# A change to a kernel

A Trainium2 kernel in raw Bass. Each change is traced through the code before it is run; then its result is given, and at the end why.

## The inputs

From the reference program:

~~~python
kernel_name = 'mk_audio_tower_d1_tok_audfeat256_r4_a49ae5'
~~~

The reference program's inputs, by name, type and shape:

~~~text
x: float32 [32, 4, 250]
L0_tok_W1: float32 [64, 4]
L0_tok_b1: float32 [64]
L0_tok_W2: float32 [64, 64]
L0_tok_b2: float32 [64]
L0_tok_W3: float32 [64, 4]
L0_tok_b3: float32 [64]
L0_tok_W4: float32 [64, 64]
L0_tok_b4: float32 [64]
L0_attn_e: float32 [4, 512, 64]
L0_attn_p: float32 [512, 64]
L0_attn_ln_scale: float32 [64]
L0_attn_W_q: float32 [8, 64, 64]
L0_attn_W_k: float32 [8, 64, 64]
L0_attn_W_v: float32 [8, 64, 64]
L0_attn_W_o: float32 [64, 512]
L0_attn_gamma: float32 [1, 8, 1, 1]
L0_ffn_gate_w: float32 [64, 16]
L0_ffn_gate_b: float32 [16]
L0_ffn_w1: float32 [16, 64, 128]
L0_ffn_b1: float32 [16, 128]
L0_ffn_w2: float32 [16, 128, 64]
L0_ffn_b2: float32 [16, 64]
L0_ffn_gamma: float32 [64]
L0_ffn_beta: float32 [64]
~~~

## The kernel

This version passes the check below. Parts that the changes do not touch are left out, as marked.

~~~python
from contextlib import ExitStack
import numpy as np
import concourse.bass as bass
from concourse import mybir
ALU = mybir.AluOpType
ACT = mybir.ActivationFunctionType
AX = mybir.AxisListType
F32 = mybir.dt.float32
F32R = mybir.dt.float32r
BF16 = mybir.dt.bfloat16
ds = bass.ds
B, D_IN, L = 32, 4, 250
D = 64
H = 8
E = 16
F = 128
G = 16
R = 128 // E
STEPS = 8
T = L // 2
PAIRS = B // 2
C = 2 * L
CH = 4
NCHUNK = PAIRS * CH
LANES = 4
ROUNDS = 2
LP = PAIRS // (ROUNDS * LANES)
EPS = 1e-5
BIG = 3.0e38
PARTS = 3
XROWS = PARTS * PARTS * D_IN
AROWS = XROWS + PARTS
HALF = 64
XK = HALF + AROWS
ONES2 = 1.0019378662109375
Q_ROW, ONE_ROW, K_ROW, S_ROWS = 64, 80, 96, 112
C_IDENT = 0
C_W1, C_W2, C_MS1, C_MS2 = 128, 129, 130, 131
C_IND = 132
C_II = C_IND + H
C_COLS = C_II + D
def constants():
# ... lines 43 to 53 left out
    c[:, C_II:C_II + D] = np.tile(np.eye(D), (2, 1))
# ... lines 55 to 58 left out
def build(nc, cst, xin, xparts, acws, w24, wqT, wkT, wvT, woT, wq, wk, gam, lns,
          gw, gb, w1, b1, w2, b2, fg, fb, out):
    with ExitStack() as ctx:
        def sb(name, shape, dt=F32):
            return ctx.enter_context(nc.sbuf_tensor(name, shape, dt))
        def sem(name):
            return ctx.enter_context(nc.semaphore(name))
        def f32(ap):
            return ap.bitcast(F32)
        bank = [ctx.enter_context(nc.psum_tensor(f"bank{i}", [128, 512], F32)) for i in range(8)]
# ... lines 69 to 72 left out
        gam_sb, lns_sb = sb("gam_sb", [128, H]), sb("lns_sb", [T, D])
        gw_sb, gb_sb = sb("gw_sb", [D, E]), sb("gb_sb", [T, E])
        b1_sb, nb1 = sb("b1_sb", [128, G]), sb("nb1", [128, G])
        w1_sb, w2_sb = sb("w1_sb", [128, G, 128]), sb("w2_sb", [128, G, D])
# ... lines 77 to 96 left out
        qkw = sb("qkw", [T, CH, S_ROWS])
        lg = sb("lg", [T, 8, CH, E])
        top = sb("top", [T, 12, CH])
        desc = sb("desc", [T, E])
        wtok = sb("wtok", [T, CH, E, R])
# ... lines 102 to 106 left out
        def phase(*tensors):
            with ExitStack() as scope:
                return [[scope.enter_context(nc.sbuf_tensor(f"{name}{j}", shape, dt)) for j in range(n)]
                        for name, n, shape, dt in tensors]
# ... lines 111 to 153 left out
        b_y, b_f, b_half, b_res = sem("b_y"), sem("b_f"), sem("b_half"), sem("b_res")
        c_ln, c_hn, c_xt, c_s1, c_lg, c_gate, c_e, c_wt, c_wbs = (
            sem(n) for n in ("c_ln", "c_hn", "c_xt", "c_s1", "c_lg", "c_gate", "c_e", "c_wt", "c_wbs"))
        c_up, c_relu, c_gated, c_gatep, c_dn = (sem(n) for n in ("c_up", "c_relu", "c_gated", "c_gatep", "c_dn"))
        c_inv, c_yz, c_yl, c_yh, c_y, c_f, c_yt, c_fin, c_gres, c_pout, c_out, c_half = (
            sem(n) for n in ("c_inv", "c_yz", "c_yl", "c_yh", "c_y", "c_f", "c_yt", "c_fin", "c_gres", "c_pout", "c_out", "c_half"))
        def full(t):
            return t[tuple(slice(None) for _ in t.shape)]
        def gate_count(p, n):
            first = min(n, 13) + max(0, n - 16)
            return n if p == 0 else GATE + (p - 1) * (GATE - 3) + first
        def wait(eng, s, value):
            if not (isinstance(value, int) and value <= 0):
                eng.wait_ge(s, value)
        W_LOADS = [(wqv_sb[0:64, :, :], wqT), (wko_sb[0:64, :, :], wkT),
                   (wqv_sb[64:128, :, :], wvT), (wko_sb[64:128, :, :], woT)]
        S_LOADS = [(c_sb, cst), (acws_sb, acws)]
        A_LOADS = [(w24_sb, w24), (gam_sb, gam)]
        B_LOADS = [(wraw[:, 0, :], wq), (wraw[:, 1, :], wk), (lns_sb, lns), (gw_sb, gw), (gb_sb, gb),
                   (w1_sb, w1), (b1_sb, b1), (w2_sb, w2), (b2raw, b2), (fg_sb, fg), (fb_sb, fb)]
        def steps(step, first):
            for p in range(first, PAIRS + 2):
                step(p, p % 2, 0 <= p - 2, 0 <= p - 1 < PAIRS, p < PAIRS, p + 1 < PAIRS)
        def first_step(p):
            return p == 1
        def lane_step(t):
            return t % LANES, t // LANES
        def units_at(t):
            return [(k, s) for k, (at, s) in enumerate(FIRST_UNITS) if at == t]
        def lane_out(j):
            return bank[2 * j + 1][0:T, :].rearrange("p (c a d) -> p a c d", c=CH, a=2)
        def tokens_a(j, i):
            return h_all[:, 2 * LANES * CH * i:2 * LANES * CH * (i + 1), :]\
                .rearrange("p (a k c) d -> p a k c d", a=2, k=LANES)[:, :, j, :, :]
        def is_g(k):
            return k >= 8 and k % 2 == 0
        def score_bank(n):
            return bank[(6, 5, 7)[n % 3]]
        def unit_bank(k):
            return bank[2 + UNIT_BANKS[UNIT_ORDER.index(k)]]
        def ev_count(p, k):
            return 16 * p + (k if p == 0 else UNIT_ORDER.index(k)) + 1
        def units(v):
            return UNIT_ORDER[slice(0, 0) if v == 0 else slice(3 * (v - 1), 3 * v) if v < 3 else slice(2 * v, 2 * v + 2)]
        def valid(q):
            return 0 <= q < PAIRS
        def wait_read(eng, q, g):
            n_act = sum(k <= g for k in ACT_GROUPS)
            if g in ACT_GROUPS:
                wait(eng, c_relu, len(ACT_GROUPS) * q + n_act)
            else:
                wait(eng, c_gated, (G - len(ACT_GROUPS)) * q + g + 1 - n_act)
        def wait_gated(eng, q, g):
            if g in ACT_GROUPS:
                wait(eng, c_gatep, len(ACT_GROUPS) * q + sum(k <= g for k in ACT_GROUPS))
            else:
                wait_read(eng, q, g)
        def up_bank(g):
            return bank[4 + g % 4]
        def replicate(eng, dst, half, rev, p0, n, s, d0):
            cols = slice(p0 * C, (p0 + n) * C)
            src = xparts[rev, :, :].rearrange("p (d c) -> (p d) c", d=D_IN)[:, cols]
            eng.dma_start(dst[half:half + XROWS, d0 * C:(d0 + n) * C],
                          src.unsqueeze(1).to_broadcast([PARTS * D_IN, PARTS, n * C])).then_inc(s, 16)
        def replicas(eng, i, halves):
            for half in halves:
                replicate(eng, xa, half, 1 if half else 0, 2 * LANES * i, 2 * LANES, a_xa[i], 2 * LANES * i)
            for half in halves:
                replicate(eng, xw, half, 0 if half else 1, 2 * LANES * i + LANES, LANES, a_xw[i], LANES * i)
        def wait_scratch(eng):
            eng.wait_ge(a_scr, 16 * PARTS)
            eng.wait_ge(s_prepg, PREP_GX)
            eng.wait_ge(a_ones, 1)
        def spread_count(p):
            return 32 + 64 * p
        def wait_spread(eng, p, u):
            if u >= 2:
                eng.wait_ge(b_dup[u - 2], spread_count(p))
            elif p > 1:
                eng.wait_ge(b_dup[u + 2], spread_count(p - 1))
        def wait_low(eng, p, u):
            if u >= 2:
                eng.wait_ge(b_low[u - 2], 32 * p)
            elif p > 1:
                eng.wait_ge(b_low[u + 2], 32 * (p - 1))
        block = ctx.enter_context(nc.Block())
        @block.sync
        def _(sp):
# ... lines 242 to 247 left out
            for i in range(ROUNDS):
                replicas(sp, i, (0, HALF) if i else (0,))
                if i == 0:
                    for dst, src in B_LOADS:
                        sp.dma_start(full(dst), full(src)).then_inc(ld_b, 16)
            def spread(p, j, u):
                sp.wait_ge(b_ev, ev_count(p, 8 + 2 * u))
                wait(sp, b_sc, 16 * (p - 1))
                for a in range(2):
                    for rows in (slice(0, 64), slice(64, 128)):
                        sp.dma_start(f32(m1[j][rows, 2 * u + a, :]), f32(mtop[u % 2][64 * a:64 * a + 64, :]))\
                            .then_inc(b_dup[u], 16)
                sp.wait_ge(b_gl, 4 * p + u + 1)
                for a in range(2):
                    sp.dma_start(f32(m2[j][0:64, 2 * u + a, :]), f32(mlow[u % 2][64 * a:64 * a + 64, :]))\
                        .then_inc(b_low[u], 16)
            def duplicate(p, j, u):
                if p > 0:
                    spread(p, j, u)
                    return
                sp.wait_ge(b_ev, 16 * p + 9 + 2 * u)
                for a in range(2):
                    sp.dma_start(f32(m1[j][64 - 64 * a:128 - 64 * a, 2 * u + a, :]),
                                 f32(m1[j][64 * a:64 * a + 64, 2 * u + a, :])).then_inc(b_dup[u], 16)
            def step_b(p, j, old2, old, new, ln):
                if new:
                    duplicate(p, j, 0)
                    duplicate(p, j, 1)
                    sp.wait_ge(b_s2, p + 1)
                    wait(sp, b_sc, 16 * (p - 1))
                    for k in range(2):
                        sp.dma_start(f32(m2[j][ONE_ROW + k:ONE_ROW + k + 1, :, :]),
                                     f32(s2[j][Q_ROW + k * H:Q_ROW + (k + 1) * H, :])).then_inc(b_row, 16)
                    duplicate(p, j, 2)
                    duplicate(p, j, 3)
            steps(step_b, 0)
            for i in range(PAIRS):
                if i < PAIRS - 1:
                    sp.wait_ge(c_pout, i + 1)
                else:
                    sp.wait_ge(c_last, 1)
                src = res if i < PAIRS - 1 else res_last
                sp.dma_start(out[ds(i * 2, 2), :, :].rearrange("b (k t) d -> t (b k) d", k=2), src[:, :, :])\
                    .then_inc(c_out, 16)
            sp.wait_ge(c_out, 16 * PAIRS)
        @block.gpsimd
        def _(gp):
            count = [0]
            def done(ins):
                count[0] += 1
                ins.then_inc(s_prepg, 1)
                gp.wait_ge(s_prepg, count[0])
# ... lines 300 to 316 left out
            done(gp.memset(qkw[:, :, ONE_ROW:ONE_ROW + 2], 1.0))
            done(gp.iota(lg[:, 7, 0, :].bitcast(mybir.dt.int32), [[-1, E]], base=E, channel_multiplier=0))
            done(gp.tensor_copy(desc[:, :], lg[:, 7, 0, :].bitcast(mybir.dt.int32)))
            gp.wait_ge(ld_s, 16 * len(S_LOADS))
            gp.wait_ge(ld_b, 16 * len(B_LOADS))
            for j in range(2):
                done(gp.tensor_copy(m2[j][K_ROW:S_ROWS, :, :],
                                    c_sb[K_ROW:S_ROWS, C_IND:C_IND + H].unsqueeze(2).to_broadcast([2 * H, H, C])))
            gp.wait_ge(s_prep, PREP_W)
            for q, src in ((0, 0), (1, 1), (2, 3)):
                done(gp.tensor_copy(wqku_hi[:, q, :], wraw[:, src, :]))
            done(gp.tensor_copy(wg_hi[:, :], wraw[:, 2, :]))
            for q, src in ((0, 0), (1, 1), (2, 3)):
                done(gp.tensor_tensor(wqku_lo[:, q, :], wraw[:, src, :], f32(wqku_hi[:, q, :]), ALU.subtract))
            done(gp.tensor_tensor(wg_lo[:, :], wraw[:, 2, :], f32(wg_hi[:, :]), ALU.subtract))
            done(gp.tensor_scalar(nb1[:, :], b1_sb[:, :], -1.0, None, ALU.mult))
            done(gp.tensor_copy(b1m[:, :], b1_sb[:, :]))
            for g in ACT_GROUPS:
                done(gp.memset(b1m[:, g:g + 1], 0.0))
            done(gp.tensor_tensor(b2p[:, :, :], w2_sb[:, :, :], b1m[:, :].unsqueeze(2).to_broadcast([128, G, D]), ALU.mult))
            for n in (8, 4, 2, 1):
                done(gp.tensor_tensor(b2p[:, 0:n, :], b2p[:, 0:n, :], b2p[:, n:2 * n, :], ALU.add))
            done(gp.tensor_scalar(b2f[:, :], b2raw[:, :], 1.0 / R, None, ALU.mult))
            done(gp.tensor_tensor(b2f[:, :], b2f[:, :], b2p[:, 0, :], ALU.add))
            assert count[0] == PREP_G
            lns4 = lns_sb[:, :].unsqueeze(1).unsqueeze(1).to_broadcast([T, CH, 2, D])
            gneg4 = gneg[0:T, :].unsqueeze(1).unsqueeze(1).to_broadcast([T, CH, 2, H])
            def wide(t):
                return t.unsqueeze(2).to_broadcast([T, CH, D])
            def centred(p, s_out):
                gp.tensor_tensor(hc[:, :, :], h_all[:, ds(p * CH, CH), :], wide(aggr[:, :, 0]), ALU.subtract)\
                    .then_inc(s_out, 1)
            def b_scales(p):
# ... lines 350 to 365 left out
            def b_tokens(p):
                gp.wait_ge(b_inv, 7 * p + 7)
                centred(p, b_hc)
                gp.wait_ge(b_hc, p + 1)
                gp.tensor_tensor(z[:, :, :], hc[:, :, :], wide(inv[:, 6, :]), ALU.mult).then_inc(b_z, 1)
                gp.wait_ge(b_z, p + 1)
                wait(gp, b_xt, p)
                gp.tensor_tensor(xn[:, :, :, :], z[:, :, :].unsqueeze(2).to_broadcast([T, CH, 2, D]),
                                 lns4, ALU.mult).then_inc(b_xn, 1)
            def step_b(p, j, old2, old, new, ln):
# ... lines 376 to 380 left out
                if new:
# ... lines 382 to 389 left out
                    gp.tensor_tensor(
                        qkw[:, :, Q_ROW:Q_ROW + 2 * H].rearrange("p c (a h) -> p c a h", a=2),
                        qk[:, :, 0, :].unsqueeze(2).to_broadcast([T, CH, 2, H]), gneg4, ALU.mult).then_inc(b_qkw, 1)
                    gp.tensor_tensor(
                        qkw[:, :, K_ROW:K_ROW + 2 * H].rearrange("p c (a h) -> p c a h", a=2),
                        qk[:, :, 1, :].unsqueeze(2).to_broadcast([T, CH, 2, H]), gneg4, ALU.mult).then_inc(b_qkw, 1)
                if ln:
                    if p == 0:
# ... lines 398 to 418 left out
            def gate_group(q, g):
                n = len(ACT_GROUPS) * q + ACT_GROUPS.index(g)
                gp.wait_ge(c_relu, n + 1)
                gp.wait_ge(c_wbs, q + 1)
                wait(gp, c_dn, 8 * q + g // 2 - 3)
                gp.tensor_tensor(gated[g % 8][:, :], relu_sb[n % 3][:, :], wb[q % 2][:, :], ALU.mult).then_inc(c_gatep, 1)
            def c_total(q):
                gp.wait_ge(c_yl, q + 1)
                gp.wait_ge(c_yh, q + 1)
                wait(gp, c_f, q)
                gp.tensor_tensor(y_moe[:, :], y_low[:, :], y_high[:, :], ALU.add).then_inc(c_y, 1)
            def c_result(q, n):
                if n == 0:
                    gp.wait_ge(c_yz, q + 1)
                    gp.tensor_tensor(yz[:, 1, :, :], yz[:, 0, :, :], fg_sb[:, :].unsqueeze(1).to_broadcast([T, CH, D]),
                                     ALU.mult).then_inc(c_gres, 1)
                else:
                    gp.wait_ge(c_gres, 2 * q + 1)
                    gp.tensor_tensor(yz[:, 2, :, :], yz[:, 1, :, :], fb_sb[:, :].unsqueeze(1).to_broadcast([T, CH, D]),
                                     ALU.add).then_inc(c_gres, 1)
                    gp.wait_ge(c_gres, 2 * q + 2)
# ... lines 440 to 442 left out
            def step_c(p):
                if p < PAIRS + 2:
                    c_scales(p + 1)
                if p == PAIRS:
                    gp.wait_ge(b_res, PAIRS)
                    gp.tensor_tensor(h_fb[:, :, :], h_all[:, (PAIRS - 1) * CH:PAIRS * CH, :],
                                     fb_sb[:, :].unsqueeze(1).to_broadcast([T, CH, D]), ALU.add).then_inc(c_hfb, 1)
                for n, g in enumerate(ACT_GROUPS):
                    if valid(p - 1):
# ... lines 452 to 461 left out
        def _(act):
            for dst, src in S_LOADS:
                act.dma_start(full(dst), full(src)).then_inc(ld_s, 16)
            for dst, src in W_LOADS:
                act.dma_start(full(dst), full(src)).then_inc(ld_w, 16)
            for dst, src in A_LOADS:
                act.dma_start(full(dst), full(src)).then_inc(ld_a, 16)
            act.wait_ge(a_table, 1)
            act.activation(spare2[:, :], spare[:, :], ACT.Relu)
            wait_scratch(act)
            replicas(act, 0, (HALF,))
            def evac(j, i, k):
                act.wait_ge(a_mm[j], i * STEPS + k + 1)
                ps = bank[2 * j][:, 0:C].rearrange("p (b l) -> p b l", b=2)
                if k < STEPS - 1:
                    act.activation(st_a[j][:, :, 1:L + 1], ps, ACT.Relu).then_inc(a_sa[j], 1)
                else:
                    wait(act, a_c[j], i)
                    act.activation(sh0[j][0:64, :, 1:L], ps[0:64, :, 0:L - 1], ACT.Relu)
                    act.activation(sh1[j][64:128, :, 0:L - 1], ps[64:128, :, L - 2::-1], ACT.Relu)\
                        .then_inc(a_sa[j], 1)
# ... lines 483 to 497 left out
            def round_b(p, j):
                act.wait_ge(b_xt, p + 1)
                wait(act, b_s1, p)
                act.activation(rnd1[:, :], bank[0][:, 0:C], ACT.Copy).then_inc(b_rnd, 1)
                wait(act, b_sc, 16 * (p - 1))
                act.activation(s2[j][0:64, :], bank[0][0:64, 0:C], ACT.Copy).then_inc(b_rnd, 1)
            def round_rows(p):
                act.wait_ge(b_qt, p + 1)
                wait(act, b_s2, p)
                act.activation(rnd2[64:S_ROWS, :], bank[0][64:S_ROWS, 0:C], ACT.Copy).then_inc(b_rnd2, 1)
            def unit(p, j, k, src):
                act.wait_ge(b_pj, ev_count(p, k))
                if is_g(k) and p > 0:
                    u = (k - 8) // 2
                    wait_spread(act, p, u)
                    act.wait_ge(b_gl, 4 * p + u - 1)
                    act.activation(mtop[u % 2][:, :], src[:, 0:C], ACT.Copy).then_inc(b_ev, 1)
                elif is_g(k):
                    for a in range(2):
                        last = act.activation(m1[j][64 * a:64 * a + 64, k - 8 + a, :],
                                              src[64 * a:64 * a + 64, 0:C], ACT.Copy)
                    last.then_inc(b_ev, 1)
                elif k < 8:
                    wait(act, b_sum, 8 * p + k - 1)
                    act.activation(sq[k % 2][:, :, :], src[0:T, :].rearrange("p (h d) -> p h d", h=H), ACT.Square)\
                        .then_inc(b_ev, 1)
                else:
                    wait(act, b_pv, 8 * (p - 1))
                    act.activation(u_sb[j][:, (k - 8) // 2, :], src[0:T, :], ACT.Copy).then_inc(b_ev, 1)
            def first_pair(t):
                if t == FIRST_TOKENS:
                    act.wait_ge(s_prepg, PREP_G)
                    act.wait_ge(b_xt, 1)
                    act.activation(rnd1[:, :], bank[0][:, 0:C], ACT.Copy).then_inc(b_rnd, 1)
                    act.wait_ge(b_rnd, 1)
                    act.activation(s2[0][0:64, :], f32(rnd1[0:64, :]), ACT.Copy).then_inc(b_rnd, 1)
                for k, s in units_at(t):
                    unit(0, 0, k, bank[2 * lane_step(s)[0]])
                if t == FIRST_ROWS:
                    round_rows(0)
# ... lines 538 to 540 left out
            def evac_y(p, b):
                act.wait_ge(b_pv, 8 * p + 4 * b + 4)
                wait(act, b_f, p)
                act.activation(y_att[b][:, :], bank[1][:, 0:L], ACT.Copy).then_inc(b_y, 1)
            def step_b(p, j, old2, old, new, ln):
                def exps(v, c):
                    n = 2 * v + c
                    n += 16 * (p - 1)
                    act.wait_ge(b_sc, n + 1)
                    wait(act, b_pv, 8 * (p - 1) + v + 1 - PROBS)
                    act.activation(prob[(8 * (p - 1) + v) % PROBS][:, :, c, :], score_bank(n)[0:T, 0:C].rearrange("p (h l) -> p h l", h=2),
                                   ACT.Exp).then_inc(b_exp, 1)
# ... lines 553 to 572 left out
            def start_c(v):
                if v == 0:
                    normed(0)
                if v == 1:
                    tokens_c(0)
                if v == 5:
                    gate_weights(0)
                if v == 6:
                    normed(1)
                if v == 7:
                    tokens_c(1)
                    token_weights(0)
            def step_b_tail(p, j, old2, old, new, ln):
                if p == PAIRS + 1:
                    evac_y(p - 2, 1)
                else:
                    step_b(p, j, old2, old, new, ln)
            def tokens_c(q):
                act.wait_ge(c_xt, q + 1)
                if q < 2:
                    act.wait_ge(b_dup[q + 2], spread_count(PAIRS - 1))
                act.activation(cs1[q % 3][:, :], bank[2][:, 0:C], ACT.Copy).then_inc(c_s1, 1)
            def normed(q):
                act.wait_ge(c_inv, 3 * q + 3)
                wait(act, c_xt, q)
                wait(act, c_half, q - 3)
                for c in range(CH):
                    last = act.activation(cxn[q % 4][:, c, :, :], h_all[:, q * CH + c, :].unsqueeze(1).to_broadcast([T, 2, D]),
                                          ACT.Identity, bias=cnb[:, 0, c:c + 1], scale=cinv[:, 0, c:c + 1])
                last.then_inc(c_hn, 1)
            def result(q):
                act.wait_ge(c_inv, 3 * (q + 4) + 3)
                wait(act, c_gres, 2 * q - 1)
                for c in range(CH):
                    last = act.activation(yz[:, 0, c, :], yt[:, c, :], ACT.Identity, bias=cnb[:, 1, c:c + 1],
                                          scale=cinv[:, 1, c:c + 1])
                last.then_inc(c_yz, 1)
            def gate_weights(p):
                act.wait_ge(c_gate, gate_count(p, GATE_D))
                if p == 0:
                    act.activation(top[:, 7, :], top[:, 6, :], ACT.Exp).then_inc(c_e, 1)
                else:
                    act.activation(top[:, 9, :], top[:, 6, :], ACT.Sigmoid, scale=-1.0)
                    act.activation(top[:, 10, :], top[:, 6, :], ACT.Sigmoid).then_inc(c_e, 1)
            def token_weights(p):
                act.wait_ge(c_wt, p + 1)
                wait(act, c_gated, (G - len(ACT_GROUPS)) * (p - 1))
                wait(act, c_gatep, len(ACT_GROUPS) * (p - 1))
                act.activation(wb[p % 2][:, :], bank[3][:, 0:C], ACT.Copy).then_inc(c_wbs, 1)
            def slot_c(p, v):
                q = p - 1
                if v == 3 and valid(p - 2):
                    act.wait_ge(c_dn, 8 * (p - 2) + 8)
                    wait(act, c_y, p - 2)
                    act.activation(y_low[:, :], bank[0][:, 0:C], ACT.Copy).then_inc(c_yl, 1)
                    if p - 2 < PAIRS - 1:
                        act.activation(y_high[:, :], bank[1][:, 0:C], ACT.Copy).then_inc(c_yh, 1)
                if v == 4 and valid(p):
                    gate_weights(p)
                for g in (2 * v, 2 * v + 1):
                    if valid(q) and g in ACT_GROUPS:
                        n = len(ACT_GROUPS) * q + ACT_GROUPS.index(g)
                        act.wait_ge(c_up, 8 * q + v + 1)
                        wait(act, c_gatep, n - 2)
                        act.activation(relu_sb[n % 3][:, :], up_bank(g)[:, 0:C], ACT.Relu, bias=b1_sb[:, g:g + 1])\
                            .then_inc(c_relu, 1)
                if v == 1 and valid(p + 1):
                    normed(p + 1)
                if v == 5 and 0 <= p - 3 < PAIRS - 1:
                    result(p - 3)
                if v == 3 and valid(p + 1):
                    tokens_c(p + 1)
                if v == 6 and valid(p):
                    token_weights(p)
# ... lines 647 to 651 left out
        def _(dve):
            count = [0]
            def done(ins):
                count[0] += 1
                ins.then_inc(s_prep, 1)
                dve.wait_ge(s_prep, count[0])
# ... lines 658 to 661 left out
            dve.wait_ge(a_split, 1)
            dve.tensor_tensor(x_res[:, :, :], x_in[:, :, :], x_part[:, :, 0, :], ALU.subtract).then_inc(a_split, 1)
            dve.wait_ge(a_split, 2)
            dve.tensor_copy(x_part[:, :, 1, :], x_res[:, :, :]).then_inc(a_split, 1)
            dve.wait_ge(a_split, 3)
            dve.tensor_tensor(x_part[:, :, 2, :], x_res[:, :, :], x_part[:, :, 1, :], ALU.subtract).then_inc(a_split, 1)
            dve.wait_ge(ld_s, 16 * len(S_LOADS))
            dve.tensor_tensor(awt[:, 0, 0, :], acws_sb[0:XK, 0, :], acws_sb[0:XK, 1, :], ALU.add)
# ... lines 670 to 677 left out
            def weights():
                dve.wait_ge(ld_a, 16 * len(A_LOADS))
                dve.tensor_scalar(g2[:, :], gam_sb[:, :], 2.0, None, ALU.mult)
                dve.tensor_scalar(gneg[:, :], gam_sb[:, :], -1.0, None, ALU.mult)
                done(dve.tensor_scalar(cap_lo[:, :], gam_sb[:, :], 0.0, None, ALU.is_lt))
                done(dve.tensor_scalar(cap_hi[:, :], cap_lo[:, :], BIG, 1.0, ALU.mult, ALU.add))
                dve.wait_ge(s_wprod, 1)
                dve.tensor_tensor(wraw[:, 2, :].rearrange("p (h d) -> p h d", h=H),
                                  bank[6][:, :].rearrange("p (h d) -> p h d", h=H),
                                  g2[:, :].unsqueeze(2).to_broadcast([128, H, D]), ALU.mult)
                done(dve.tensor_copy(wraw[:, 3, :], bank[7][:, :]))
                assert count[0] == PREP_W
            def evac(j, i, k):
                dve.wait_ge(a_mm[j], i * STEPS + k + 1)
                ps = bank[2 * j + 1][:, 0:C].rearrange("p (b l) -> p b l", b=2)
                if k < STEPS - 1:
                    dve.tensor_scalar(st_b[j][:, :, 1:L + 1], ps, 0.0, None, ALU.max).then_inc(a_sb[j], 1)
                else:
                    wait(dve, a_c[j], i)
                    dve.tensor_scalar(sh1[j][0:64, :, 1:L], ps[0:64, :, 0:L - 1], 0.0, None, ALU.max)
                    dve.tensor_scalar(sh0[j][64:128, :, 0:L - 1], ps[64:128, :, L - 2::-1], 0.0, None, ALU.max)\
                        .then_inc(a_sb[j], 1)
            def body_a(i):
# ... lines 701 to 705 left out
                for j in range(1, LANES, 2):
                    dve.wait_ge(a_c[j], i + 1)
                    wait(dve, a_t[j], i)
                    dve.tensor_scalar(miu[j][:, :], bank[2 * j][:, 0:C], 0.0, None, ALU.max).then_inc(a_miu[j], 1)
                for j in range(0, LANES, 2):
                    dve.wait_ge(a_t[j], i + 1)
                    dve.tensor_copy(tokens_a(j, i), lane_out(j)).then_inc(a_h[j], 1)
            def norm(p, s_ln):
                norm_stats(p, s_ln)
                norm_aggr(p, s_ln)
            def norm_stats(p, s_ln):
                for c in range(CH):
                    last = dve.bn_stats(stats[:, c, :], h_all[:, ds(p * CH + c, 1), :])
                last.then_inc(s_ln, 1)
            def norm_aggr(p, s_ln):
                dve.wait_ge(s_ln, 2 * p + 1)
                wait(dve, b_xn if s_ln is b_ln else c_hn, p)
                dve.memset(spare[:, :], 0.0)
                for c in range(CH):
                    last = dve.bn_aggr(aggr[:, c, :], stats[:, c, :])
                last.then_inc(s_ln, 1)
            def stack_b(p, j):
                dve.wait_ge(b_rnd, 2 * p + (2 if p else 1))
                wait(dve, b_sc, 16 * (p - 1))
                dve.scalar_tensor_tensor(s1[j][:, :], f32(rnd1[:, :]), c_sb[:, C_MS1:C_MS1 + 1],
                                         bank[0][:, 0:C], ALU.mult, ALU.add).then_inc(b_s1, 1)
            def stack_rows(p, j):
                dve.wait_ge(b_rnd2, p + 1)
                dve.scalar_tensor_tensor(s2[j][64:S_ROWS, :], f32(rnd2[64:S_ROWS, :]),
                                         c_sb[64:S_ROWS, C_MS2:C_MS2 + 1], bank[0][64:S_ROWS, 0:C],
                                         ALU.mult, ALU.add).then_inc(b_s2, 1)
            def square_sum(p, n):
                if n == 0:
                    wait(dve, b_qkw, 2 * p)
                dve.wait_ge(b_sum, 8 * p + n + 1)
                dve.tensor_reduce(qk[:, n // 2, n % 2, :], sq2[n % 2][:, :, :], AX.X, ALU.add).then_inc(b_red, 1)
            def low_part(p, j, k, src):
                dve.wait_ge(b_ev, ev_count(p, k))
                if p > 0:
                    u = (k - 8) // 2
                    wait_low(dve, p, u)
                    dve.tensor_tensor(mlow[u % 2][:, :], src[:, 0:C], f32(mtop[u % 2][:, :]), ALU.subtract)\
                        .then_inc(b_gl, 1)
                    return
                for a in range(2):
                    rows, h = slice(64 * a, 64 * a + 64), k - 8 + a
                    last = dve.tensor_tensor(m2[j][0:64, h, :], src[rows, 0:C], f32(m1[j][rows, h, :]), ALU.subtract)
                last.then_inc(b_gl, 1)
            def first_pair(t):
# ... lines 755 to 780 left out
            def residual(p, k):
                rows = h_all[:, ds(p * CH, CH), :]
                part = bank[0][0:T, :].rearrange("p (c a d) -> p c a d", c=CH, a=2)[:, :, k, :]
                if k == 0:
                    dve.wait_ge(b_f, p + 1)
                    dve.tensor_tensor(z2[:, :, :], part, rows, ALU.add).then_inc(b_half, 1)
                else:
                    dve.wait_ge(b_half, p + 1)
                    dve.tensor_tensor(rows, part, z2[:, :, :], ALU.add).then_inc(b_res, 1)
            def step_b(p, j, old2, old, new, ln):
                def caps(v, hh):
                    h = (2 * v + hh) % H
                    dve.wait_ge(b_exp, 16 * (p - 1) + 2 * v + 2)
                    part = prob[(8 * (p - 1) + v) % PROBS][:, hh, :, :]
                    dve.tensor_scalar(part, part, cap_hi[0:T, h:h + 1], cap_lo[0:T, h:h + 1], ALU.min, ALU.max)\
                        .then_inc(b_cap, 1)
                def unit(k):
                    if 2 <= k < 8:
                        square_sum(p, k - 2)
                    if is_g(k):
                        low_part(p, j, k, unit_bank(k))
# ... lines 802 to 829 left out
            def start_c(v):
                if v >= 2:
                    for g in (2 * v - 4, 2 * v - 3):
                        group_c(0, g)
            def c_stats(q):
                for c in range(CH):
                    last = dve.bn_stats(stats[:, c, :], h_all[:, q * CH + c, :])
                last.then_inc(c_ln, 1)
            def c_aggr(q):
                dve.wait_ge(c_ln, 2 * q + 1)
                wait(dve, c_inv, 3 * q)
                for c in range(CH):
                    last = dve.bn_aggr(cagg[:, 0, c, :], stats[:, c, :])
                last.then_inc(c_ln, 1)
            def step_b_tail(p, j, old2, old, new, ln):
                if p == PAIRS + 1:
                    pass
                else:
                    step_b(p, j, old2, old, new, ln)
            def gate_step(p, n):
                def done(ins):
                    ins.then_inc(c_gate, 1)
                def wide(t):
                    return t.unsqueeze(2).to_broadcast([T, CH, E])
                dsc = desc[:, :].unsqueeze(1).to_broadcast([T, CH, E])
                if n == 0:
                    dve.wait_ge(c_lg, p + 1)
                else:
                    dve.wait_ge(c_gate, gate_count(p, n - 1 if n == GATE_D else n))
                if n == 0:
                    parts = bank[3][0:T, 0:CH * E].rearrange("p (c e) -> p c e", c=CH)
                    done(dve.tensor_tensor(lg[:, 0, :, :], parts, gb_sb[:, :].unsqueeze(1).to_broadcast([T, CH, E]),
                                           ALU.add))
                k, src = (0, lg[:, 0, :, :]) if n < 7 else (1, lg[:, 3, :, :])
                if n in (1, 7):
                    done(dve.tensor_reduce(top[:, 2 * k, :], src, AX.X, ALU.max))
                if n in (2, 9):
                    done(dve.tensor_tensor(lg[:, 1, :, :], src, wide(top[:, 2 * k, :]), ALU.is_equal))
                if n in (3, 10):
                    done(dve.tensor_tensor(lg[:, 5, :, :], lg[:, 1, :, :], dsc, ALU.mult))
                if n in (4, 11):
                    done(dve.tensor_reduce(top[:, 2 * k + 1, :], lg[:, 5, :, :], AX.X, ALU.max))
                if n in (5, 12):
                    done(dve.tensor_tensor(lg[:, 2 + 2 * k, :, :], lg[:, 5, :, :], wide(top[:, 2 * k + 1, :]),
                                           ALU.is_equal))
                if n == 6:
                    done(dve.scalar_tensor_tensor(lg[:, 3, :, :], lg[:, 2, :, :], -BIG, lg[:, 0, :, :],
                                                  ALU.mult, ALU.add))
                if n == 8:
                    done(dve.tensor_tensor(top[:, 6, :], top[:, 2, :], top[:, 0, :], ALU.subtract))
                if n == (13 if p == 0 else 16):
                    dve.wait_ge(c_e, p + 1)
                if n == 13:
                    done(dve.tensor_scalar(top[:, 8, :], top[:, 7, :], 1.0, None, ALU.add))
                if n == 14:
                    done(dve.reciprocal(top[:, 9, :], top[:, 8, :]))
                if n == 15:
                    done(dve.tensor_tensor(top[:, 10, :], top[:, 9, :], top[:, 7, :], ALU.mult))
                if n == 16:
                    dve.tensor_tensor(lg[:, 5, :, :], lg[:, 2, :, :], wide(top[:, 9, :]), ALU.mult)
                    done(dve.tensor_tensor(lg[:, 6, :, :], lg[:, 4, :, :], wide(top[:, 10, :]), ALU.mult))
                if n == 17:
                    wait(dve, c_wt, p)
                    first, second = (lg[:, k, :, :].unsqueeze(3).to_broadcast([T, CH, E, R]) for k in (5, 6))
                    done(dve.tensor_tensor(wtok[:, :, :, :], first, second, ALU.add))
            def fused(q, g):
                dve.wait_ge(c_up, 8 * q + g // 2 + 1)
                dve.wait_ge(c_wbs, q + 1)
                wait(dve, c_dn, 8 * q + g // 2 - 3)
                dve.scalar_tensor_tensor(gated[g % 8][:, :], up_bank(g)[:, 0:C], nb1[:, g:g + 1], wb[q % 2][:, :],
                                         ALU.max, ALU.mult).then_inc(c_gated, 1)
            def with_input(q, k):
                part = bank[2][0:T, :].rearrange("p (c a d) -> p c a d", c=CH, a=2)[:, :, k, :]
                if k == 0:
                    dve.wait_ge(c_f, q + 1)
                    dve.wait_ge(c_hn, q + 1)
                    dve.tensor_tensor(yh[:, :, :], part, cxn[q % 4][:, :, 0, :], ALU.add).then_inc(c_half, 1)
                else:
                    dve.wait_ge(c_half, q + 1)
                    wait(dve, c_yz, q)
                    dve.tensor_tensor(yt[:, :, :], part, yh[:, :, :], ALU.add).then_inc(c_yt, 1)
            def result(q):
                dve.wait_ge(c_yt, q + 1)
                wait(dve, c_inv, 3 * (q + 4))
                for c in range(CH):
                    last = dve.bn_stats(stats2[:, c, :], yt[:, c, :])
                last.then_inc(c_fin, 1)
                dve.wait_ge(c_fin, 2 * q + 1)
                for c in range(CH):
                    last = dve.bn_aggr(cagg[:, 1, c, :], stats2[:, c, :])
                last.then_inc(c_fin, 1)
            def last_sum(q):
                dve.wait_ge(c_yl, q + 1)
                dve.wait_ge(c_dn, 8 * q + 8)
                dve.wait_ge(c_f, q)
                dve.tensor_tensor(y_moe[:, :], bank[1][:, 0:C], y_low[:, :], ALU.add).then_inc(c_y, 1)
            def last_result(q):
                dve.wait_ge(c_fin, 2 * q + 2)
                for c in range(CH):
                    last = dve.scalar_tensor_tensor(y_fg[:, c, :], yt[:, c, :], cagg[:, 1, c, 0:1], fg_sb[:, :],
                                                    ALU.subtract, ALU.mult)
                last.then_inc(c_yfg, 1)
                dve.wait_ge(c_yfg, 1)
# ... lines 933 to 940 left out
            GATE_AT = {2: (0,), 3: (1, 2, 3), 4: (4, 5, 6), 5: (7, 8, 9), 6: (10, 11), 7: (12, 16), 8: (17,)}
# ... lines 942 to 972 left out
        def _(pe):
# ... lines 974 to 983 left out
            def xterms(j, i, k):
                p0 = (2 * i * LANES + j) * C
                p1, q = p0 + LANES * C, (i * LANES + j) * C
                lo, hi = slice(0, AROWS), slice(HALF, XK)
                a, b = bank[2 * j], bank[2 * j + 1]
                x1 = xw[:, q:q + C] if k % 2 else xa[:, p1:p1 + C]
                pe.matmul(a[0:64, 0:C], acw[lo, 0, :], xa[lo, p0:p0 + C], start=True, stop=k == 0)
                pe.matmul(b[64:128, 0:C], acw[hi, 0, :], xa[hi, p0:p0 + C], start=True, stop=k == 0)
                pe.matmul(a[64:128, 0:C], acw[lo, 0, :], x1[lo, :], start=True, stop=k == 0)
                return pe.matmul(b[0:64, 0:C], acw[hi, 0, :], x1[hi, :], start=True, stop=k == 0)
            def states(j):
                lo, hi = slice(0, 64), slice(64, 128)
                for src, cols in ((st_a[j], lo), (st_b[j], hi)):
                    for rows, dst in ((lo, bank[2 * j]), (hi, bank[2 * j + 1])):
                        last = pe.matmul(dst[cols, 0:C].rearrange("p (b l) -> p b l", b=2), w24_sb[rows, 0, :],
                                         src[rows, :, 0:L], start=False, stop=True)
                return last
            def bank_free(j, i, k):
                held = (k - 1) * LANES + j
                if i == ROUNDS - 1 and held == FIRST_TOKENS - 1:
                    pe.wait_ge(b_s1, 1)
                if i == ROUNDS - 1 and held == FIRST_ROWS - 1:
                    pe.wait_ge(b_s2, 1)
                for n, (t, s) in enumerate(FIRST_UNITS):
                    if i == ROUNDS - 1 and s == held:
                        if is_g(n):
                            pe.wait_ge(b_gl, (n - 8) // 2 + 1)
                        else:
                            pe.wait_ge(b_ev, n + 1)
# ... lines 1013 to 1057 left out
            def tokens_b(p):
                pe.wait_ge(b_xn, p + 1)
                wait(pe, b_s2, p)
                for c in range(CH):
                    last = pe.transpose(bank[0][:, c * T:(c + 1) * T],
                                        xn[:, c, :, :].rearrange("p a d -> p (a d)"), ident[0:T, 0:T])
                last.then_inc(b_xt, 1)
            def rows_b(p):
                pe.wait_ge(b_qkw, 2 * p + 2)
                wait(pe, b_res, p - 1)
                for c in range(CH):
                    last = pe.transpose(bank[0][0:S_ROWS, c * T:(c + 1) * T], qkw[:, c, :], ident[0:T, 0:T])
                last.then_inc(b_qt, 1)
            def project(j, k, dst):
                c, q = (k // 2, k % 2) if k < 8 else ((k - 8) // 2, 2)
                for hi_lo, first in ((0, True), (1, False)):
                    if not is_g(k):
                        w = (wqku_hi, wqku_lo)[hi_lo]
                        last = pe.matmul(dst[0:T, :], s1[j][:, c * T:(c + 1) * T], w[:, q, :],
                                         start=first, stop=not first)
                    else:
                        w = (wg_hi, wg_lo)[hi_lo]
                        last = pe.matmul(dst[:, 0:C], w[:, (k - 8) * 64:(k - 6) * 64],
                                         s1[j][:, :], start=first, stop=not first)
                last.then_inc(b_pj, 1)
            def first_pair(t):
                def emptied(s):
                    lane, step = lane_step(s)
                    pe.wait_ge(a_sa[lane], (ROUNDS - 1) * STEPS + step + 1)
                    return lane
# ... lines 1088 to 1114 left out
            def fold_b(p):
                pe.wait_ge(b_y, 2 * p + 2)
                for c in range(CH):
                    last = pe.transpose(bank[0][0:T, c * 128:(c + 1) * 128],
                                        y_att[c // 2][:, (c % 2) * T:(c % 2 + 1) * T], ident)
                last.then_inc(b_f, 1)
# ... lines 1121 to 1187 left out
            def start_c(v):
                if v == 1:
                    pe.wait_ge(b_ev, 16 * PAIRS)
                    pe.wait_ge(b_gl, 4 * PAIRS)
                    tokens_c(0)
                if v == 2:
                    logits(0)
                if v == 7:
                    tokens_c(1)
                    weights_c(0)
            def step_b_tail(p, j, old2, old, new, ln):
                if p == PAIRS + 1:
                    for n in (6, 7):
                        for hh in range(2):
                            products(p - 2, n, j, hh)
                else:
                    step_b(p, j, old2, old, new, ln)
            LO, HI = slice(0, 64), slice(64, 128)
            def up(q, v):
                if v == 0:
                    pe.wait_ge(c_s1, q + 1)
                for g in (2 * v, 2 * v + 1):
                    wait_read(pe, *((q, g - 4) if g >= 4 else (q - 1, g + 12)))
                for cols in (LO, HI):
                    for g, rows in ((2 * v, LO), (2 * v + 1, HI)):
                        last = pe.matmul(up_bank(g)[cols, 0:C], w1_sb[rows, g, cols], cs1[q % 3][rows, :],
                                         start=True, stop=True)
                last.then_inc(c_up, 1)
            def extra(q):
                pe.wait_ge(c_wbs, q + 1)
                for cols, part in ((LO, slice(0, L)), (HI, slice(L, C))):
                    for rows, y in ((LO, bank[0]), (HI, bank[1])):
                        pe.matmul(y[cols, part], b2f[rows, :], wb[q % 2][rows, part], start=False, stop=False,
                                  skip_group_check=True)
            def down(q, v):
                if v == 0 and q == 0:
                    pe.wait_ge(b_res, PAIRS)
                for g in (2 * v, 2 * v + 1):
                    wait_gated(pe, q, g)
                for rows, y, copied in ((LO, bank[0], c_yl), (HI, bank[1], c_yh)):
                    if v == 0:
                        wait(pe, copied, q)
                    for g, cols in ((2 * v, LO), (2 * v + 1, HI)):
                        last = pe.matmul(y[cols, 0:C], w2_sb[rows, g, :], gated[g % 8][rows, :],
                                         start=v == 0, stop=v == 7, skip_group_check=True)
                last.then_inc(c_dn, 1)
            def logits(p):
                pe.wait_ge(c_s1, p + 1)
                wait(pe, c_wbs, p)
                for c in range(CH):
                    for lo, hi in ((0, 64), (64, T)):
                        last = pe.matmul(bank[3][lo:hi, c * E:(c + 1) * E], cs1[p % 3][LO, c * T + lo:c * T + hi],
                                         gw_sb[:, :], start=True, stop=True)
                last.then_inc(c_lg, 1)
            def tokens_c(q):
                pe.wait_ge(c_hn, q + 1)
                wait(pe, c_yt, q - 3)
                for c in range(CH):
                    last = pe.transpose(bank[2][:, c * T:(c + 1) * T],
                                        cxn[q % 4][:, c, :, :].rearrange("p a d -> p (a d)"), ident[0:T, 0:T])
                last.then_inc(c_xt, 1)
            def weights_c(p):
                pe.wait_ge(c_gate, gate_count(p, GATE))
                wait(pe, c_wbs, p)
                for c in range(CH):
                    last = pe.transpose(bank[3][:, c * T:(c + 1) * T],
                                        wtok[:, c, :, :].rearrange("p e r -> p (e r)"), ident[0:T, 0:T])
                last.then_inc(c_wt, 1)
            def fold_c(q):
                pe.wait_ge(c_y, q + 1)
                pe.wait_ge(c_s1, min(q + 4, PAIRS))
                for c in range(CH):
                    last = pe.transpose(bank[2][0:T, c * 128:(c + 1) * 128], y_moe[:, c * T:(c + 1) * T], ident)
                last.then_inc(c_f, 1)
# ... lines 1262 to 1286 left out
SPLIT = (1, 3, 4)
FIRST_NORM, FIRST_TOKENS, FIRST_ROWS, SECOND_NORM, THIRD_NORM = 0, 9, 21, 17, 27
FIRST_UNITS = ((11, 9), (11, 10), (13, 11), (13, 12), (15, 13), (15, 14), (17, 15), (17, 16),
               (18, 17), (19, 18), (20, 19), (22, 21), (23, 22), (24, 23), (25, 24), (26, 25))
UNIT_ORDER = (8, 0, 1, 2, 10, 3, 4, 5, 6, 7, 9, 12, 11, 14, 13, 15)
UNIT_BANKS = (0, 1, 2, 1, 0, 2, 1, 2, 0, 1, 2, 0, 1, 2, 1, 0)
PREP_A = 5
PREP_W = 8
PREP_GX = 1
PREP_GA = PREP_GX + 6 * LANES
PREP_G = PREP_GA + 36
GATE_D = 9
PROBS = 6
ACT_GROUPS = (1, 4, 6, 9, 12, 14)
GATE = 18
def kernel(**inputs):
    import concourse.bacc as bacc
    from concourse.bass_utils import run_bass_kernel_spmd
    def a(name):
        return np.asarray(inputs[name])
    def rows(x, n):
        return np.broadcast_to(x[None], (n,) + x.shape)
    def stacked(w, bias, halves):
        o = np.zeros((128, D), np.float32)
        for r in range(halves):
            if w is not None:
                o[r * HALF:r * HALF + XROWS] = np.tile(np.repeat(w.T, PARTS, axis=0), (PARTS, 1))
            o[r * HALF + XROWS:r * HALF + AROWS] = bias
        return o
# ... lines 1316 to 1321 left out
    arrays = {
# ... lines 1323 to 1326 left out
        "w24": np.stack([np.tile(W2T, (2, 1)), np.tile(W4T, (2, 1))], axis=1),
# ... lines 1328 to 1331 left out
        "wq": np.tile(w_q.transpose(1, 0, 2).reshape(D, H * D), (2, 1)),
        "wk": np.tile(w_k.transpose(1, 0, 2).reshape(D, H * D), (2, 1)),
# ... lines 1334 to 1337 left out
        "w1": np.tile(w1.transpose(1, 2, 0, 3).reshape(D, G, 128), (2, 1, 1)),
# ... lines 1339 to 1346 left out
    for name, v in arrays.items():
        v = np.ascontiguousarray(v)
        ins[f"in_{name}"] = v
        args[name] = nc.dram_tensor(f"in_{name}", v.shape, mybir.dt.from_np(v.dtype), kind="ExternalInput").ap()
    out = nc.dram_tensor("out", (B, L, D), F32, kind="ExternalOutput").ap()
    xparts = nc.dram_tensor("xparts", (2, PARTS, D_IN * B * L), BF16, kind="Internal").ap()
# ... lines 1353 to 1356 left out
~~~

## The check

Each version is built for the chip and then run in the instruction-level simulator with its race detector on. The run must end, and the outputs must be finite and agree with the reference within bounds. A version can fail by a data race, a semaphore race, a deadlock, NaN or inf, wrong values, a read of memory that it has not written, or a refusal by the build. The simulator fills memory that was never written with NaN and refuses most reads of bytes that still belong to an earlier tile. The race detector takes semaphore waits and drains, with what follows from them, as order. Queue order serves between TensorE's matmuls and transposes, except in the row-tile case below; on another engine it does not order a compute instruction's write after an earlier compute instruction's read, whatever the distance. It also counts as data races, when nothing orders them, two engines on one PSUM bank and 32-partition quadrant, reads included; two matmuls from different row tiles of one tiling mode into one bank and quadrant; and two Pool instructions in which different Q7 cores both read or both write the same 16 partitions, the cores being counted from each operand's start partition. A wait on an engine's compute instruction covers its earlier compute instructions. Most reads of SBUF or PSUM bytes last written under another tensor's name are refused, padding included.

## Change 1, to the kernel above

~~~diff
--- before.py
+++ after.py
@@ -187,6 +187,11 @@
                 .rearrange("p (a k c) d -> p a k c d", a=2, k=LANES)[:, :, j, :, :]
         def is_g(k):
             return k >= 8 and k % 2 == 0
+        def gate_ps(k):
+            slot = {1: 1, 3: 1, 5: 2, 2: 3, 4: 4}[k]
+            return bank[3][0:T, slot * CH * E:(slot + 1) * CH * E].rearrange("p (c e) -> p c e", c=CH)
+        def top_of(k):
+            return bank[3][0:T, 5 * CH * E:5 * CH * E + CH] if k == 0 else top[:, 2 * k, :]
         def score_bank(n):
             return bank[(6, 5, 7)[n % 3]]
         def unit_bank(k):
@@ -860,23 +865,23 @@
                     parts = bank[3][0:T, 0:CH * E].rearrange("p (c e) -> p c e", c=CH)
                     done(dve.tensor_tensor(lg[:, 0, :, :], parts, gb_sb[:, :].unsqueeze(1).to_broadcast([T, CH, E]),
                                            ALU.add))
-                k, src = (0, lg[:, 0, :, :]) if n < 7 else (1, lg[:, 3, :, :])
+                k, src = (0, lg[:, 0, :, :]) if n < 7 else (1, gate_ps(3))
                 if n in (1, 7):
-                    done(dve.tensor_reduce(top[:, 2 * k, :], src, AX.X, ALU.max))
+                    done(dve.tensor_reduce(top_of(k), src, AX.X, ALU.max))
                 if n in (2, 9):
-                    done(dve.tensor_tensor(lg[:, 1, :, :], src, wide(top[:, 2 * k, :]), ALU.is_equal))
+                    done(dve.tensor_tensor(gate_ps(1), src, wide(top_of(k)), ALU.is_equal))
                 if n in (3, 10):
-                    done(dve.tensor_tensor(lg[:, 5, :, :], lg[:, 1, :, :], dsc, ALU.mult))
+                    done(dve.tensor_tensor(gate_ps(5), gate_ps(1), dsc, ALU.mult))
                 if n in (4, 11):
-                    done(dve.tensor_reduce(top[:, 2 * k + 1, :], lg[:, 5, :, :], AX.X, ALU.max))
+                    done(dve.tensor_reduce(top[:, 2 * k + 1, :], gate_ps(5), AX.X, ALU.max))
                 if n in (5, 12):
-                    done(dve.tensor_tensor(lg[:, 2 + 2 * k, :, :], lg[:, 5, :, :], wide(top[:, 2 * k + 1, :]),
+                    done(dve.tensor_tensor(gate_ps(2 + 2 * k), gate_ps(5), wide(top[:, 2 * k + 1, :]),
                                            ALU.is_equal))
                 if n == 6:
-                    done(dve.scalar_tensor_tensor(lg[:, 3, :, :], lg[:, 2, :, :], -BIG, lg[:, 0, :, :],
+                    done(dve.scalar_tensor_tensor(gate_ps(3), gate_ps(2), -BIG, lg[:, 0, :, :],
                                                   ALU.mult, ALU.add))
                 if n == 8:
-                    done(dve.tensor_tensor(top[:, 6, :], top[:, 2, :], top[:, 0, :], ALU.subtract))
+                    done(dve.tensor_tensor(top[:, 6, :], top_of(1), top_of(0), ALU.subtract))
                 if n == (13 if p == 0 else 16):
                     dve.wait_ge(c_e, p + 1)
                 if n == 13:
@@ -886,11 +891,11 @@
                 if n == 15:
                     done(dve.tensor_tensor(top[:, 10, :], top[:, 9, :], top[:, 7, :], ALU.mult))
                 if n == 16:
-                    dve.tensor_tensor(lg[:, 5, :, :], lg[:, 2, :, :], wide(top[:, 9, :]), ALU.mult)
-                    done(dve.tensor_tensor(lg[:, 6, :, :], lg[:, 4, :, :], wide(top[:, 10, :]), ALU.mult))
+                    dve.tensor_tensor(gate_ps(5), gate_ps(2), wide(top[:, 9, :]), ALU.mult)
+                    done(dve.tensor_tensor(lg[:, 6, :, :], gate_ps(4), wide(top[:, 10, :]), ALU.mult))
                 if n == 17:
                     wait(dve, c_wt, p)
-                    first, second = (lg[:, k, :, :].unsqueeze(3).to_broadcast([T, CH, E, R]) for k in (5, 6))
+                    first, second = (t.unsqueeze(3).to_broadcast([T, CH, E, R]) for t in (gate_ps(5), lg[:, 6, :, :]))
                     done(dve.tensor_tensor(wtok[:, :, :, :], first, second, ALU.add))
             def fused(q, g):
                 dve.wait_ge(c_up, 8 * q + g // 2 + 1)
~~~

### Trace

1. The diff by hunk.
   - New helpers: `gate_ps(k)` gives `bank[3][0:T, slot*64:(slot+1)*64]` viewed as [125, 4, 16]. Keys 1 and 3 map to columns 64..128, 5 to 128..192, 2 to 192..256, 4 to 256..320. `top_of(0)` is columns 320..324; `top_of(1)` is `top[:, 2, :]`.
   - Gate steps 1 to 12: planes `lg` 1, 2, 3, 4, 5 and `top` row 0 move to these PSUM columns. `lg[:, 0]` stays in SBUF.
   - Gate steps 16 and 17: plane 5 is in PSUM, and `lg[:, 6]` stays in SBUF. No semaphore, wait or increment changes.

2. Shapes and keys. CH*E = 64, so the highest column is 324, or 1296 bytes of a 2048-byte bank. The calls use keys 1, 3, 5, 2+2k = 2 or 4, and the literals 2, 4, 5, so every lookup hits. `top_of(0)` is [125, 4], which is what a reduce of [125, 4, 16] over X yields; `wide` turns it into [125, 4, 16]. Step 17 broadcasts `gate_ps(5)` to [125, 4, 16, 8], the same shape as the `lg` view it replaces, with c and e still contiguous. `bank[3]` and `top` are both names of `build`, visible to the helpers.

3. Does any VectorE instruction now take two tensor inputs from PSUM? The Trainium skill's PSUM page says the second would be read as zeros. The inputs by step:
   - 1: `lg[:, 0]`. 2: `lg[:, 0]` from SBUF, `top_of(0)` from PSUM.
   - 3 and 10: `gate_ps(1)` from PSUM, `dsc` from SBUF. 4 and 11: `gate_ps(5)` alone.
   - 5 and 12: `gate_ps(5)` from PSUM, `top[:, 1 or 3]` from SBUF.
   - 6: `gate_ps(2)` from PSUM, `lg[:, 0]` from SBUF. 7: `gate_ps(3)` alone.
   - 8: `top_of(1)` from SBUF, `top_of(0)` from PSUM. 9: `gate_ps(3)` from PSUM, `top[:, 2]` from SBUF.
   - 16: `gate_ps(2)` with `top` 9, then `gate_ps(4)` with `top` 10. 17: `gate_ps(5)` from PSUM, `lg[:, 6]` from SBUF.
   There is one PSUM input at most everywhere. All PSUM writes are F32, the legal four-byte width, and every access starts at partition 0. No Pool instruction among the printed lines touches `bank[3]`.

4. Do keys 1 and 3 sharing columns 64..128 spoil a value? Step 2 writes plane 1 and step 3 consumes it. Step 6 writes plane 3 over it, after waiting for count 6, so step 3 has finished. Step 7 reads plane 3. Step 9 compares plane 3 with `top` 2 and writes plane 1 at the same addresses, element onto itself, with no shift. Plane 3 has no reader after step 9. Step 10 reads the new plane 1. The values equal the old ones.

5. Step 9 is the odd wait: `n - 1 if n == GATE_D`, so it waits for count 8, which covers steps 0 to 7. The read of columns 64..128 by step 7 and the write by step 6 are covered. Step 8 may still be running; it reads column 320..324 and `top` 2 and writes `top` 6, none of which step 9 writes. This pair is clean.

6. Planes 5, 2 and 4. Step 3 writes plane 5 and steps 4 and 5 read it; step 10 overwrites it after count 10. Steps 11 and 12 read it. Step 16 overwrites it, waiting for count 16 when p = 0. For p = 1, `gate_count(1, 16)` is 18 + 0 + 13 + 0 = 31, meaning steps 0 to 12 of that pair are done, so step 12 has completed. Plane 2 is written at step 5, read at 6 and 16, with no overlap with slot 1, 2 or 4. Plane 4 is written at 12 and read at 16. Step 17 waits for count 17 at p = 0 and 18 + 14 = 32 at p = 1; the increment of the second instruction of step 16 covers the first, which has no increment of its own. Read-after-write therefore never rests on queue order.

7. Are all scratch bytes written before they are read? Columns 320..324 by step 1, slot 1 by step 2, slot 2 by step 3, slot 3 by step 5, slot 4 by step 12. All go by the name `bank3`. At p = 0 the earlier contents are never read.

8. Can TensorE write `bank[3]` while steps 1 to 17 use it? This is the large new exposure, since formerly only step 0 read this bank. `logits(p)` increments `c_lg`, and step 0 waits for `c_lg >= p + 1`. The next writer, `weights_c(p)`, waits for `gate_count(p, GATE)`: 18 for p = 0, 33 for p = 1 (13 + steps 16 and 17), and 18 + 14·15 + 15 = 243 for p = 15. Thus the transposes over columns 0..500, which destroy every plane, come after the last read in step 17.

9. Can ScalarE read the bank at that time? `token_weights(p)` waits for `c_wt >= p + 1`, later than `weights_c(p)`. It then increments `c_wbs`. `logits(p + 1)` waits for `c_wbs >= p + 1`, and step 0 of pair p + 1 waits for its `c_lg`. The cycle is therefore TensorE, VectorE, TensorE, ScalarE, TensorE for each pair, with no overlap. In a middle pair, p = 7: `logits(7)` needs `c_wbs` 7, the gate needs `c_lg` 8, the copy needs `c_wt` 8.

10. Other users of bank 3. Unit banks are 2, 3, 4 in the attention part, with ScalarE and VectorE readers. `start_c` waits for `b_ev` 16·PAIRS and `b_gl` 4·PAIRS before `tokens_c(0)` and then `logits(0)`, so these reads are over. Score banks are 5, 6, 7; `up_bank` is 4 to 7; `down`, `extra` and `y_low`/`y_high` use 0 and 1; `fold_c`, `tokens_c` and `with_input` use 2. `lane_out` belongs to the convolution part. The bodies of `products`, `scores`, `group_c`, `step_c` and `outputs` are partly left out and are not guessed at.

11. Written bits. `logits` uses start and stop together on columns 0..64. VectorE writes neither set nor clear bits, and no matmul accumulates onto the scratch columns: the following TensorE work there is transposes. Nothing gets added to leftover plane data, and the next `logits` matmuls again use start=True.

12. Cross-pair reuse. Step 1 of pair p + 1 writes column 320..324, last read by step 8 of pair p, whose completion is covered by the count of 10 before step 10, and last covered by the transposes and copy, both ordered by the `c_wbs` and `c_lg` chain. ScalarE's `gate_weights` reads `top` 6 and 7, which still live in SBUF; it never needs `top` 0.

13. No wait moved, so no new deadlock or semaphore race arises. The riskiest new access is the long occupation of bank 3 by steps 1 to 17 against the transposes; `pe.wait_ge(c_gate, gate_count(p, GATE))` closes it, with `c_wbs` closing the other side. The forecast is a pass, with the residual risk in lines left out.

Verdict before the run: it passes the check (chance of passing: 90 in 100).

### Result

The version passed the check.

## Why change 1 passed

A near version failed with a data race:

~~~text
PsumBankConflict: PSUM bank conflict (core 0): Activation WRITE(bank3) and the earlier DVE WRITE(bank3) both use PSUM bank 3, partitions 0-31, and nothing orders them: the earlier instruction is DVE instruction #815 and engine Activation is only synchronized with DVE instructions through #814.
Prior Instruction I-6600 : DVE TensorTensor wait:S[c_gate]>=26 out=[dt.float32@bank3_set+128:[[512, 125], [1, 64]]] in=[dt.float32@bank3_set+128:[[512, 125], [1, 64]], dt.float32@top_set+8:[[48, 125], [1, 4], [0, 16]]] op=AluOpType.is_equal  update:S[c_gate]++1
[cut]
~~~

From that version to this one (the hunks that bear on the fault; 2 others are left out):

~~~diff
--- before.py
+++ after.py
@@ -189,9 +189,8 @@
             return k >= 8 and k % 2 == 0
         def gate_ps(k):
-            slot = {0: 0, 1: 1, 3: 1, 5: 2}[k]
-            return bank[3][0:T, (slot + 1) * CH * E:(slot + 2) * CH * E].rearrange("p (c e) -> p c e", c=CH)
-        def weight_ps(k):
-            at = 4 * CH * E + (k - 9) * CH
-            return bank[3][0:T, at:at + CH]
+            slot = {1: 1, 3: 1, 5: 2, 2: 3, 4: 4}[k]
+            return bank[3][0:T, slot * CH * E:(slot + 1) * CH * E].rearrange("p (c e) -> p c e", c=CH)
+        def top_of(k):
+            return bank[3][0:T, 5 * CH * E:5 * CH * E + CH] if k == 0 else top[:, 2 * k, :]
         def score_bank(n):
             return bank[(6, 5, 7)[n % 3]]
@@ -619,6 +618,6 @@
                     act.activation(top[:, 7, :], top[:, 6, :], ACT.Exp).then_inc(c_e, 1)
                 else:
-                    act.activation(weight_ps(9), top[:, 6, :], ACT.Sigmoid, scale=-1.0)
-                    act.activation(weight_ps(10), top[:, 6, :], ACT.Sigmoid).then_inc(c_e, 1)
+                    act.activation(top[:, 9, :], top[:, 6, :], ACT.Sigmoid, scale=-1.0)
+                    act.activation(top[:, 10, :], top[:, 6, :], ACT.Sigmoid).then_inc(c_e, 1)
             def token_weights(p):
                 act.wait_ge(c_wt, p + 1)
@@ -865,11 +864,11 @@
                 if n == 0:
                     parts = bank[3][0:T, 0:CH * E].rearrange("p (c e) -> p c e", c=CH)
-                    done(dve.tensor_tensor(gate_ps(0), parts, gb_sb[:, :].unsqueeze(1).to_broadcast([T, CH, E]),
+                    done(dve.tensor_tensor(lg[:, 0, :, :], parts, gb_sb[:, :].unsqueeze(1).to_broadcast([T, CH, E]),
                                            ALU.add))
-                k, src = (0, gate_ps(0)) if n < 7 else (1, gate_ps(3))
+                k, src = (0, lg[:, 0, :, :]) if n < 7 else (1, gate_ps(3))
                 if n in (1, 7):
-                    done(dve.tensor_reduce(top[:, 2 * k, :], src, AX.X, ALU.max))
+                    done(dve.tensor_reduce(top_of(k), src, AX.X, ALU.max))
                 if n in (2, 9):
-                    done(dve.tensor_tensor(gate_ps(1), src, wide(top[:, 2 * k, :]), ALU.is_equal))
+                    done(dve.tensor_tensor(gate_ps(1), src, wide(top_of(k)), ALU.is_equal))
                 if n in (3, 10):
                     done(dve.tensor_tensor(gate_ps(5), gate_ps(1), dsc, ALU.mult))
~~~

`gate_weights(p)` waits for `gate_count(p, GATE_D)`. At p = 1 that is 18 + 9 = 27, the count after gate step 8. Gate step 9 waits one count earlier, 26, because of `n - 1 if n == GATE_D`. ScalarE's sigmoids can therefore run beside step 9, which now writes `gate_ps(1)` in bank 3.

This is harmless here because the ScalarE side stays in SBUF: `act.activation(top[:, 9, :], top[:, 6, :], ACT.Sigmoid, scale=-1.0)` and its `top[:, 10, :]` partner.

The near version sent those outputs to `weight_ps(9)` and `weight_ps(10)`, columns 256 to 264 of bank 3. Its message names a DVE `is_equal` with `wait:S[c_gate]>=26` and `out` at `bank3_set+128`, which is step 9 writing that version's `gate_ps(1)`. Activation was ordered only through #814, most likely step 8. The columns were disjoint, yet the deciding rule, from the stated check and the Trainium skill's PSUM page, goes by bank and 32-partition quadrant.

The other bank 3 users among the printed lines are ordered. `weights_c` waits for `gate_count(p, GATE)`, `token_weights` for `c_wt`, and the next `logits` for `c_wbs`. Each gate instruction also takes at most one tensor from PSUM.

On a chip. No chip run of this version is shown, and a pass in the simulator leaves that open.

The trace in hindsight. The forecast was right. Steps 8 and 9 decided it by ordering the transposes, the copy and the next logits around the gate. Step 5 found the early wait of step 9 but tested it only against VectorE's own step 8. Step 9 considered only `token_weights` on ScalarE; the engine that runs beside gate step 9 is in `gate_weights`, reached only in passing in step 12.

Step 12 is false in "reads `top` 6 and 7": it reads `top` 6 only, and writes `top` 7 at p = 0 or `top` 9 and 10 later. The counts 31, 32, 33 and 243 recompute correctly. Step 10 left partly unprinted bodies open; the pass settles those for the checker.

To carry over. When VectorE scratch moves into a PSUM bank, list every ScalarE instruction that may run beside each step, especially one with a deliberately early wait, and check that none touches that bank and quadrant, even in other columns.
